# Windowed edge-count pass: low one-hots moved to GpSimd, PSUM evacuation shared between ScalarE and VectorE

A Trainium2 kernel in raw Bass, reviewed for correctness before it was run.

## The reference

~~~python
import numpy as np
import jax
import jax.numpy as jnp
def _softmax(x, axis=-1):
    return jax.nn.softmax(x, axis=axis)
def _gelu(x):
    return jax.nn.gelu(x, approximate=True)
def _silu(x):
    return jax.nn.silu(x)
def _sigmoid(x):
    return jax.nn.sigmoid(x)
def _layernorm(x, axis=-1, eps=1e-05):
    m = jnp.mean(x, axis=axis, keepdims=True)
    v = jnp.var(x, axis=axis, keepdims=True)
    return (x - m) / jnp.sqrt(v + eps)
def _scatter_add(tgt, idx, src, axis=0):
    return tgt.at[idx].add(src)
def _segment_sum(src, seg, n):
    return jax.ops.segment_sum(src, seg, n)
kernel_name = 'mk_gnn_preln_d2_gnn_r8_50b163'
def setup_inputs(seed: int=0):
    np.random.seed(seed)
    _w = jnp.asarray
    def _rec_inputs():
        import jax
        import jax.numpy as jnp
        _gk = jax.random.key(seed)
        x = -0.0001006 + 1 * jax.random.normal(jax.random.fold_in(_gk, 1), (12500, 96), jnp.float32)
        _s = jax.random.randint(jax.random.fold_in(_gk, 2), (200000,), 0, 12500, jnp.int32)
        _d = jax.random.randint(jax.random.fold_in(_gk, 3), (200000,), 0, 12500, jnp.int32)
        _loop = jnp.arange(12500, dtype=jnp.int32)
        src = jnp.concatenate([_s, _d, _loop])
        dst = jnp.concatenate([_d, _s, _loop])
        _o = jnp.argsort(dst, stable=True)
        src = src[_o]
        dst = dst[_o]
        edge_attr_4 = 0.000714719 + 1.00021 * jax.random.normal(jax.random.fold_in(_gk, 11), (412500, 4), jnp.float32)
        return (x, src, dst, edge_attr_4)
    x, src, dst, edge_attr_4 = _rec_inputs()
    def _L0_gnn_setup():
        import jax, jax.numpy as jnp
        import numpy as np
        EPS = 1e-05
        def _mlp(h, W, b, gamma, beta):
            h = jax.nn.relu(h @ W + b)
            mu = jnp.mean(h, axis=0)
            var = jnp.mean(jnp.square(h - mu), axis=0)
            return gamma * (h - mu) * jax.lax.rsqrt(var + EPS) + beta
        key = jax.random.key(seed)
        ks = jax.random.split(key, 10)
        N, E, C_in, C_out, E_dim = (6250, 100000, 96, 96, 4)
        x = jax.random.normal(ks[0], (N, C_in), dtype=jnp.float32)
        edge_index = jax.random.randint(ks[1], (2, E), 0, N, dtype=jnp.int64)
        edge_attr = jax.random.normal(ks[2], (E, E_dim), dtype=jnp.float32)
        s = lambda fan_in: 1.0 / np.sqrt(fan_in)
        W_node = jax.random.uniform(ks[3], (C_in, C_out), jnp.float32, -s(C_in), s(C_in))
        b_node = jnp.zeros((C_out,), jnp.float32)
        g_node = jnp.ones((C_out,), jnp.float32)
        beta_node = jnp.zeros((C_out,), jnp.float32)
        W_edge = jax.random.uniform(ks[4], (E_dim, C_out), jnp.float32, -s(E_dim), s(E_dim))
        b_edge = jnp.zeros((C_out,), jnp.float32)
        g_edge = jnp.ones((C_out,), jnp.float32)
        beta_edge = jnp.zeros((C_out,), jnp.float32)
        M_in = 2 * C_in + C_out
        W_msg = jax.random.uniform(ks[5], (M_in, C_out), jnp.float32, -s(M_in), s(M_in))
        b_msg = jnp.zeros((C_out,), jnp.float32)
        g_msg = jnp.ones((C_out,), jnp.float32)
        beta_msg = jnp.zeros((C_out,), jnp.float32)
        return dict(x=x, edge_index=edge_index, edge_attr=edge_attr, W_node=W_node, b_node=b_node, g_node=g_node, beta_node=beta_node, W_edge=W_edge, b_edge=b_edge, g_edge=g_edge, beta_edge=beta_edge, W_msg=W_msg, b_msg=b_msg, g_msg=g_msg, beta_msg=beta_msg)
    _L0_gnn_all = _L0_gnn_setup()
    _L0_gnn_in = {k: v for k, v in _L0_gnn_all.items() if k in ('W_node', 'b_node', 'g_node', 'beta_node', 'W_edge', 'b_edge', 'g_edge', 'beta_edge', 'W_msg', 'b_msg', 'g_msg', 'beta_msg')}
    del _L0_gnn_all
    def _L1_gnn_setup():
        import jax, jax.numpy as jnp
        import numpy as np
        N_NODES = 6250
        N_EDGES = 100000
        C = 96
        HID = 32
        def _gcn_conv(x, W, edge_index, n_nodes):
            src, dst = (edge_index[0], edge_index[1])
            loop = jnp.arange(n_nodes, dtype=src.dtype)
            src = jnp.concatenate([src, loop])
            dst = jnp.concatenate([dst, loop])
            deg = jax.ops.segment_sum(jnp.ones_like(dst, dtype=x.dtype), dst, num_segments=n_nodes)
            dinv = jnp.where(deg > 0, jax.lax.rsqrt(deg), 0.0)
            norm = dinv[src] * dinv[dst]
            h = x @ W
            msg = h[src] * norm[:, None]
            return jax.ops.segment_sum(msg, dst, num_segments=n_nodes)
        key = jax.random.key(seed)
        ks = jax.random.split(key, 7)
        x = jax.random.normal(ks[0], (N_NODES, C), dtype=jnp.float32)
        edge_index = jax.random.randint(ks[1], (2, N_EDGES), 0, N_NODES, dtype=jnp.int64)
        W_gcn = jax.random.normal(ks[2], (C, 3 * C), dtype=jnp.float32) / np.sqrt(C)
        W1 = jax.random.normal(ks[3], (3 * C, HID), dtype=jnp.float32) / np.sqrt(3 * C)
        b1 = jnp.zeros((HID,), dtype=jnp.float32)
        W2 = jax.random.normal(ks[4], (HID, C), dtype=jnp.float32) / np.sqrt(HID)
        b2 = jnp.zeros((C,), dtype=jnp.float32)
        return {'x': x, 'W_gcn': W_gcn, 'W1': W1, 'b1': b1, 'W2': W2, 'b2': b2, 'edge_index': edge_index}
    _L1_gnn_all = _L1_gnn_setup()
    _L1_gnn_in = {k: v for k, v in _L1_gnn_all.items() if k in ('W_gcn', 'W1', 'b1', 'W2', 'b2')}
    del _L1_gnn_all
    return {'x': x, 'src': src, 'dst': dst, 'edge_attr_4': edge_attr_4, 'L0_gnn_W_node': _L0_gnn_in['W_node'], 'L0_gnn_b_node': _L0_gnn_in['b_node'], 'L0_gnn_g_node': _L0_gnn_in['g_node'], 'L0_gnn_beta_node': _L0_gnn_in['beta_node'], 'L0_gnn_W_edge': _L0_gnn_in['W_edge'], 'L0_gnn_b_edge': _L0_gnn_in['b_edge'], 'L0_gnn_g_edge': _L0_gnn_in['g_edge'], 'L0_gnn_beta_edge': _L0_gnn_in['beta_edge'], 'L0_gnn_W_msg': _L0_gnn_in['W_msg'], 'L0_gnn_b_msg': _L0_gnn_in['b_msg'], 'L0_gnn_g_msg': _L0_gnn_in['g_msg'], 'L0_gnn_beta_msg': _L0_gnn_in['beta_msg'], 'L1_gnn_W_gcn': _L1_gnn_in['W_gcn'], 'L1_gnn_W1': _L1_gnn_in['W1'], 'L1_gnn_b1': _L1_gnn_in['b1'], 'L1_gnn_W2': _L1_gnn_in['W2'], 'L1_gnn_b2': _L1_gnn_in['b2']}
def reference(x, src, dst, edge_attr_4, L0_gnn_W_node, L0_gnn_b_node, L0_gnn_g_node, L0_gnn_beta_node, L0_gnn_W_edge, L0_gnn_b_edge, L0_gnn_g_edge, L0_gnn_beta_edge, L0_gnn_W_msg, L0_gnn_b_msg, L0_gnn_g_msg, L0_gnn_beta_msg, L1_gnn_W_gcn, L1_gnn_W1, L1_gnn_b1, L1_gnn_W2, L1_gnn_b2):
    import jax
    import jax.numpy as jnp
    def _L0_gnn_ref(x, edge_index, edge_attr, W_node, b_node, g_node, beta_node, W_edge, b_edge, g_edge, beta_edge, W_msg, b_msg, g_msg, beta_msg):
        import jax, jax.numpy as jnp
        import numpy as np
        EPS = 1e-05
        def _mlp(h, W, b, gamma, beta):
            h = jax.nn.relu(h @ W + b)
            mu = jnp.mean(h, axis=0)
            var = jnp.mean(jnp.square(h - mu), axis=0)
            return gamma * (h - mu) * jax.lax.rsqrt(var + EPS) + beta
        node_feat = _mlp(x, W_node, b_node, g_node, beta_node)
        edge_feat = _mlp(edge_attr, W_edge, b_edge, g_edge, beta_edge)
        row, col = (edge_index[0], edge_index[1])
        message = jnp.concatenate([x[row], x[col], edge_feat], axis=1)
        message = _mlp(message, W_msg, b_msg, g_msg, beta_msg)
        agg = jax.ops.segment_sum(message, col, num_segments=node_feat.shape[0])
        return agg + node_feat
    def _L1_gnn_ref(x, W_gcn, W1, b1, W2, b2, edge_index):
        import jax, jax.numpy as jnp
        import numpy as np
        N_NODES = 6250
        N_EDGES = 100000
        C = 96
        HID = 32
        def _gcn_conv(x, W, edge_index, n_nodes):
            src, dst = (edge_index[0], edge_index[1])
            loop = jnp.arange(n_nodes, dtype=src.dtype)
            src = jnp.concatenate([src, loop])
            dst = jnp.concatenate([dst, loop])
            deg = jax.ops.segment_sum(jnp.ones_like(dst, dtype=x.dtype), dst, num_segments=n_nodes)
            dinv = jnp.where(deg > 0, jax.lax.rsqrt(deg), 0.0)
            norm = dinv[src] * dinv[dst]
            h = x @ W
            msg = h[src] * norm[:, None]
            return jax.ops.segment_sum(msg, dst, num_segments=n_nodes)
        n_nodes = x.shape[0]
        features = _gcn_conv(x, W_gcn, edge_index, n_nodes)
        update = jax.nn.relu(features @ W1 + b1) @ W2 + b2
        return x + update
    edge_index = jnp.stack([src, dst])
    h = jnp.maximum(_layernorm(x, axis=-1), 0.0)
    x = x + _L0_gnn_ref(h, edge_index, edge_attr_4, L0_gnn_W_node, L0_gnn_b_node, L0_gnn_g_node, L0_gnn_beta_node, L0_gnn_W_edge, L0_gnn_b_edge, L0_gnn_g_edge, L0_gnn_beta_edge, L0_gnn_W_msg, L0_gnn_b_msg, L0_gnn_g_msg, L0_gnn_beta_msg)
    h = jnp.maximum(_layernorm(x, axis=-1), 0.0)
    x = x + _L1_gnn_ref(h, L1_gnn_W_gcn, L1_gnn_W1, L1_gnn_b1, L1_gnn_W2, L1_gnn_b2, edge_index)
    return x
_drawn_inputs = setup_inputs
def setup_inputs(seed=0):
    import zlib
    import numpy as np
    out = dict(_drawn_inputs(seed))
    spreads = {'L0_gnn_b_node': (0.0, 0.711),
     'L0_gnn_g_node': (1.0, 0.6),
     'L0_gnn_beta_node': (0.0, 0.8),
     'L0_gnn_b_edge': (0.0, 0.1),
     'L0_gnn_g_edge': (1.0, 0.2),
     'L0_gnn_beta_edge': (0.0, 0.274),
     'L0_gnn_b_msg': (0.0, 0.1),
     'L0_gnn_g_msg': (1.0, 0.2),
     'L0_gnn_beta_msg': (0.0, 0.1),
     'L1_gnn_b1': (0.0, 0.8),
     'L1_gnn_b2': (0.0, 0.8)}
    factors = {'L1_gnn_W_gcn': 3.392, 'L1_gnn_W1': 4.523, 'L1_gnn_W2': 2.795}
    for name, (base, spread) in spreads.items():
        noise = np.random.default_rng([zlib.crc32(name.encode()), seed]).standard_normal(out[name].shape)
        drawn = base * np.exp(spread * noise) if base else spread * noise
        out[name] = jnp.asarray(drawn.astype(out[name].dtype))
    for name, factor in factors.items():
        out[name] = (out[name] * factor).astype(out[name].dtype)
    return out
~~~

## The kernel before

This version passed the check below.

Parts that the change does not touch are left out, as marked.

~~~python
import concourse.bass as bass
from concourse import mybir
from contextlib import ExitStack
FP32 = mybir.dt.float32
BF16 = mybir.dt.bfloat16
F16 = mybir.dt.float16
I32 = mybir.dt.int32
ALU = mybir.AluOpType
ACT = mybir.ActivationFunctionType
AX = mybir.AxisListType.X
RMAX = bass.bass_isa.ReduceOp.max
RADD = bass.bass_isa.ReduceOp.add
C = 96
KE = 4
H = 32
P = 128
TILE = 128
SUP = 4
ES = TILE * SUP
W = P - C
CH = 512
CT = CH // P
PARTS = 3
KR = PARTS * PARTS * KE
EPS = 1e-5
SPILL = 6
GT = 21
SLOT = 6
QS = GT * SLOT
NEG = -1e30
class Dims:
    def __init__(self, n, e):
# ... lines 33 to 39 left out
        self.T = self.S * SUP
        self.NG = -(-self.SV * SUP // GT)
        self.TD = GT * self.NG
class Signal:
    def __init__(self, handle, ahead):
# ... lines 45 to 49 left out
class Turns:
    def __init__(self, count, unroll, plain=None):
        self.count, self.unroll = count, unroll
        self.loops = (count if plain is None else plain) // unroll
    def earlier(self, i, k, n):
        return i + (k - n) // self.unroll, (k - n) % self.unroll
    def absent(self, i, k):
        return isinstance(i, int) and not 0 <= self.unroll * i + k < self.count
    def run(self, engine, step, lag):
        for k in range(self.count + lag):
            step(k // self.unroll, k % self.unroll)
def gnn_kernel(nc, d, a, out):
    N, E, NP, NT, NCH, SV, S, EP, T = d.N, d.E, d.NP, d.NT, d.NCH, d.SV, d.S, d.EP, d.T
    NG, TD = d.NG, d.TD
    ctx = ExitStack()
    with ctx:
        ctx.enter_context(nc.allow_non_contiguous_dma(reason="short rows of node tables and parameters"))
        def sb(name, shape, dt=FP32):
            return ctx.enter_context(nc.sbuf_tensor(name, shape, dt))
        stage_sems = []
        def sem(name):
            stage_sems.append(nc.alloc_semaphore(name))
# ... lines 72 to 78 left out
        turn = nc.alloc_semaphore("turn")
        def dram(name, shape, dt=FP32):
            return nc.dram_tensor(name, shape, dt, kind="Internal").ap()
# ... lines 82 to 87 left out
        NSPILL = SV // SPILL
# ... lines 89 to 97 left out
        ident = sb("ident", [P, P])
        iota_p = sb("iota_p", [P, P])
        iota_w = iota_p[:, 0:W]
        pcol = sb("pcol", [P, 1])
        ones = sb("ones", [P, P])
# ... lines 103 to 115 left out
        B_NODE, G_NODE, T_NODE, B_EDGE, G_EDGE, T_EDGE, G_MSG, T_MSG = range(8)
# ... lines 117 to 141 left out
        psum = ctx.enter_context(nc.psum_tensor("psum", [P, 8 * 512], FP32))
# ... lines 143 to 149 left out
        NPC = 4 * nodes.loops
        AC = KE * EP // P // NPC
# ... lines 152 to 184 left out
        SH = S // 2
        NH = NT // 2
        dflat = dstrel[:, :, :].rearrange("p s t -> p (s t)")
        dst_tiles = a["dst_row"][:, 0:TD * TILE]
        NR = 7
        RB = TD // NR
        rel_first = psum[:, 512:(1 + NR) * 512].rearrange("p (b f) -> p b f", f=512)[:, :, 0:RB]
        rep_g = rhs[0:GT, :, :].rearrange("p a b -> p (a b)")[:, 0:P]
        pre_f = pre[:, :, :, :].rearrange("p k t c -> p (k t c)")
        gt_i = pre_f[0:GT, 0:NG].bitcast(I32)
        gt_f = pre_f[0:GT, NG:2 * NG + 1]
        slotcol = pre_f[:, 2 * NG + 1:2 * NG + 2]
        slots_chk = sT[:, 0:TD]
        with nc.Block() as block:
            @block.sync
            def _(sp):
                sp.dma_start(dst_i[:, :], a["dst"]).then_inc(l_dst, 16)
                sp.dma_start(we_f, a["W_edge"]).then_inc(l_we, 16)
                sp.dma_start(gbase_i[:, :], dst_tiles.rearrange("o (g e) -> o g e", e=GT * TILE)[:, :, 0]).then_inc(l_gb, 16)
                sp.dma_start(gt_i, dst_tiles.rearrange("o (g j e) -> j (o g) e", j=GT, e=TILE)[:, :, 0]).then_inc(l_gb, 16)
                for h in range(2):
                    sp.dma_start(x_all[:, h * NH:(h + 1) * NH, :], a["x"][:, h * NH:(h + 1) * NH, :]).then_inc(l_x[h], 16)
# ... lines 207 to 233 left out
            def _(g):
# ... lines 235 to 237 left out
                g.affine_select(out=ident[:, :], in_=ident[:, :], compare_op=ALU.not_equal, fill=1.0,
                                base=0, pattern=[[-1, P]], channel_multiplier=1).then_inc(c_pool, 1)
                g.iota(iota_p[:, :], [[1, P]], base=0, channel_multiplier=0,
                       allow_small_or_imprecise_dtypes=True).then_inc(c_pool, 1)
                g.iota(pcol[:, :], [[0, 1]], base=-C, channel_multiplier=1,
# ... lines 243 to 254 left out
                g.memset(limits[:, 0:1], float(W - 1)).then_inc(c_pool, 1)
                g.memset(limits[:, 2:3], float(SLOT - 1)).then_inc(c_pool, 1)
                g.memset(limits[:, 4:5], float(P - 1)).then_inc(c_pool, 1)
                g.affine_select(out=rep_g, in_=rep_g, compare_op=ALU.is_ge, fill=0.0,
                                base=0, pattern=[[1, P]], channel_multiplier=-SLOT).then_inc(c_pool, 1)
                g.wait_ge(c_pool, 18)
                g.affine_select(out=rep_g, in_=rep_g, compare_op=ALU.is_ge, fill=0.0,
                                base=SLOT - 1, pattern=[[-1, P]], channel_multiplier=SLOT).then_inc(c_pool, 1)
                for h in range(2):
                    t = slice(h * NH, (h + 1) * NH)
# ... lines 265 to 283 left out
            def _(dve):
# ... lines 285 to 302 left out
                for h in range(2):
                    dve.wait_ge(base_mm, h + 1)
                    s = slice(h * SH, (h + 1) * SH)
                    link(dve.tensor_scalar(winid[:, s], bank[h][:, 0:SH], pcol[:, :], None, ALU.add))
                    link(dve.tensor_tensor(dstrel[:, s, :], dst3[:, s, :],
                                           bank[h][:, 0:SH].unsqueeze(2).to_broadcast([P, SH, SUP]), ALU.subtract))
# ... lines 309 to 311 left out
                dve.wait_ge(l_gb, 32)
                dve.tensor_scalar(rep_g[0:1, :], rep_g[0:1, :], -1.0, None, ALU.add).then_inc(gb_ok, 1)
                dve.tensor_copy(gt_f[:, 0:NG], gt_i).then_inc(gb_ok, 1)
                for h in range(2):
                    t = slice(h * NH, (h + 1) * NH)
                    dve.wait_ge(l_x[h], 16)
                    link(dve.tensor_reduce(mean[:, t], x_all[:, t, :], AX, ALU.add))
                    dve.tensor_scalar(mean[:, t], mean[:, t], 1.0 / C, None, ALU.mult).then_inc(mean_ok, 1)
                dve.wait_ge(rel_mm, NR)
                link(dve.tensor_tensor(slots_chk.rearrange("p (b f) -> p b f", f=RB),
                                       dflat[:, 0:TD].rearrange("p (b f) -> p b f", f=RB), rel_first, ALU.subtract))
                dve.tensor_reduce(flag_f[:, 2:3], slots_chk, AX, ALU.max).then_inc(viol_ok, 1)
                dve.tensor_reduce(flag_f[:, 3:4], slots_chk, AX, ALU.min, negate=True).then_inc(viol_ok, 1)
                dve.wait_ge(gb_mm, 1)
                link(dve.scalar_tensor_tensor(slotcol, bank[0][:, NG:NG + 1], -float(SLOT), pcol[:, :], ALU.mult, ALU.add))
                link(dve.tensor_scalar(slotcol, slotcol, float(C), None, ALU.add))
                link(dve.tensor_scalar(grel[:, :], bank[0][:, 0:NG], slotcol, None, ALU.add))
                dve.tensor_reduce(flag_f[0:QS, 4:5], grel[0:QS, :], AX, ALU.max).then_inc(viol_ok, 1)
                dve.tensor_reduce(flag_f[0:QS, 5:6], grel[0:QS, :], AX, ALU.min, negate=True).then_inc(viol_ok, 1)
# ... lines 331 to 372 left out
        NSTAT = -(-N // CH)
# ... lines 374 to 382 left out
        def piece_part0(act, i, k):
# ... lines 384 to 387 left out
            act.wait_ge(o_split.sem, o_split.at(c - 4))
            act.activation(parts[:, 0, k, :], araw[:, k % 2, :], ACT.Copy).then_inc(split_0.sem, 1)
        def piece_rest1(g, i, k):
            if pieces.absent(i, k):
# ... lines 392 to 396 left out
        def piece_part1(act, i, k):
            if pieces.absent(i, k):
                return
            act.wait_ge(rest_1.sem, rest_1.at(4 * i + k))
            act.activation(parts[:, 1, k, :], ares[:, k, :], ACT.Copy).then_inc(split_1.sem, 1)
        def piece_rest2(g, i, k):
            if pieces.absent(i, k):
# ... lines 404 to 407 left out
        def piece_part2(act, i, k):
            if pieces.absent(i, k):
                return
            act.wait_ge(rest_2.sem, rest_2.at(4 * i + k))
            act.activation(parts[:, 2, k, :], ares[:, k, :], ACT.Copy).then_inc(split_2.sem, 1)
        def piece_store(sp, i, k):
            if pieces.absent(i, k):
# ... lines 415 to 442 left out
        def node_copy(act, i, k):
# ... lines 444 to 447 left out
            act.wait_ge(n_ab.sem, n_ab.at(c - 2))
            act.activation(lhs[0:C, k % 2, :], bank[k % 2][0:C, :], ACT.Copy).then_inc(n_hT.sem, 1)
        def node_products(pe, i, k):
            if nodes.absent(i, k):
# ... lines 452 to 573 left out
        HG = SPILL // 2
        EG = 4 * SPILL
        NQ = EG // HG
        NB = 4
        NX = EG // SPILL
# ... lines 579 to 582 left out
        ITER = (SV - 1) // EG
# ... lines 584 to 594 left out
        SREST = SV - ITER * EG
        with nc.Block() as block:
# ... lines 597 to 604 left out
            def spill_indices(act, i, j):
                n = NX * i + j
                act.wait_ge(x_out.sem, x_out.at(n - NX))
                act.activation(idxb[:, j, :], src_i[:, bass.ds(n * (SPILL * SUP) + (SPILL - 1) * SUP, SUP)],
                               ACT.Copy).then_inc(x_idx.sem, 1)
            def spill_gather(g, i, j):
                n = NX * i + j
# ... lines 612 to 614 left out
                for t in range(SUP):
                    g.indirect_dma_start(gbuf[:, j, t, :], None, a_tab[:, :],
                                         bass.IndirectOffsetOnAxis(ap=idxb[:, j, t:t + 1], axis=0)).then_inc(x_land[j], 16)
            def spill_store(sp, i, j):
# ... lines 619 to 624 left out
            def spill_step(sp, i, q):
                lag = 2 if q % 2 else 3
                at_i, j = i + (q // 2 - lag) // NX, (q // 2 - lag) % NX
                if isinstance(at_i, int) and not 0 <= NX * at_i + j < NSPILL:
                    return
                (spill_store if q % 2 else spill_stored)(sp, at_i, j)
# ... lines 631 to 676 left out
            def _(act):
# ... lines 678 to 683 left out
                for k in range(0, max(SREST, (NSPILL - NX * ITER) * SPILL), 2):
                    n = NX * ITER + k // SPILL
                    if k % SPILL == 0 and n < NSPILL:
                        spill_indices(act, n // NX, n % NX)
                    if k < SREST:
# ... lines 689 to 697 left out
            def _(dve):
# ... lines 699 to 717 left out
                link(dve.tensor_tensor(col(T_E), par[:, T_EDGE:T_EDGE + 1], col(TMP2), ALU.subtract))
                link(dve.tensor_scalar(trep[0:C, :], ones[0:C, :], col(T_E), None, ALU.mult))
                for b in range(2):
                    link(dve.tensor_scalar(rhs[0:C, b, :], w3[:, :], col(S_E), None, ALU.mult))
                dve.wait_ge(cst_mm, 1)
                link(dve.tensor_copy(cstb[:, :], bank[7][:, 0:C]))
        HP = 2
# ... lines 725 to 727 left out
        MT = 2 * SPILL
# ... lines 729 to 747 left out
        def gathers(k):
            return sum(not was_spilled(q) for q in range(k % 4, k + 1, 4))
        def gathered(i, k):
            return i * (16 * SUP * gathers(MT - 4 + k % 4)) + 16 * SUP * gathers(k)
# ... lines 752 to 757 left out
        def copy_indices(act, i, k):
            if msgs.absent(i, k) or was_spilled(k):
                return
            act.wait_ge(m_pre.sem, m_pre.at(MT * i + k - 4))
            act.activation(idxb[:, k % 4, :], src_i[:, bass.ds((MT * i + k) * SUP, SUP)], ACT.Copy).then_inc(idx_ok.sem, 1)
        def gather(g, i, k):
            if msgs.absent(i, k) or was_spilled(k):
# ... lines 765 to 768 left out
            for t in range(SUP):
                g.indirect_dma_start(gbuf[:, k % 4, t, :], None, a_tab[:, :],
                                     bass.IndirectOffsetOnAxis(ap=idxb[:, k % 4, t:t + 1], axis=0)).then_inc(g_land[k % 4], 16)
        def load_spilled(sp, i, k):
            if msgs.absent(i, k) or not was_spilled(k):
                return
            sp.wait_ge(m_pre.sem, m_pre.at(MT * i + k - 4))
# ... lines 776 to 820 left out
        def onehot_T(dve, i, k):
# ... lines 822 to 826 left out
            dve.tensor_scalar(lhs[C:P, k % 2, :], dstbc[C:P, (k // HP) % 2, k % HP, :], winid[C:P, bass.ds(MT * i + k, 1)],
                              None, ALU.is_equal).then_inc(ohT_ok.sem, 1)
        def onehot(dve, i, k):
            if msgs.absent(i, k):
                return
            dve.wait_ge(s_mm.sem, s_mm.at(MT * i + k - 4))
            dve.tensor_tensor(oh[:, k % 4, :, :], iota_w.unsqueeze(1).to_broadcast([P, SUP, W]),
                              dstrel[:, bass.ds(MT * i + k, 1), :].rearrange("p s t -> p (s t)").unsqueeze(2).to_broadcast([P, SUP, W]),
                              ALU.is_equal).then_inc(oh_ok.sem, 1)
        def message_product(pe, i, k):
            if msgs.absent(i, k):
# ... lines 838 to 900 left out
        YS = 4 * P + 3 * C + 1
# ... lines 902 to 904 left out
        def general_pass(tag, messages):
# ... lines 906 to 922 left out
            VSTEPS = 12 if messages else 9
            PSTEPS = 3 if messages else 1
            ASTEPS = 3
            ninit = 5
            with nc.Block() as block:
# ... lines 928 to 949 left out
                def _(g):
# ... lines 951 to 958 left out
                    with g.Fori(0, SV * SUP) as t:
                        wait_loads(g, t)
                        g.sem_inc(turn, 1)
                        def gather_rows(j, to, tab, idx):
                            g.indirect_dma_start(to, None, tab[:, :],
                                                 bass.IndirectOffsetOnAxis(ap=idx, axis=0)).then_inc(y_gath[j], 16)
                        gather_rows(0, y_ga[:, 0:wide], table, y_is)
# ... lines 966 to 969 left out
                        g.sem_inc(turn, 1)
                        g.indirect_dma_start(s_tab[:, :], bass.IndirectOffsetOnAxis(ap=y_iw, axis=0), y_gs, None).then_inc(y_scat, 16)
                @block.vector
                def _(dve):
                    dve.wait_ge(y_init, ninit)
                    with dve.Fori(0, SV * SUP) as t:
# ... lines 976 to 981 left out
                        link(dve.tensor_copy(y_dst, y_id))
                        link(dve.tensor_scalar(y_eq, y_drow, y_dst, None, ALU.is_equal))
                        link(dve.tensor_tensor(y_both, y_eq, y_low, ALU.mult))
                        link(dve.tensor_reduce(y_rank, y_both, AX, ALU.max))
# ... lines 986 to 1001 left out
                        link(dve.tensor_tensor(y_gs, bank[2][:, 0:C + 1], y_gs, ALU.add))
                    if not messages:
                        with dve.Fori(0, NT) as t:
                            dve.wait_ge(z_tr, t + 1)
# ... lines 1006 to 1023 left out
                def _(act):
                    if messages:
# ... lines 1026 to 1033 left out
                        with act.Fori(0, NT) as t:
                            act.wait_ge(z_tr, t + 1)
                            act.activation(sT[0:C + 1, bass.ds(t * P, P)], bank[0][0:C + 1, 0:P],
                                           ACT.Copy).then_inc(z_copy, 1)
        windowed = nc.values_load(flag_i[:, :], min_val=0, max_val=1)
        m0 = sem("m0")
# ... lines 1040 to 1099 left out
        PADS = SV * ES - E
# ... lines 1101 to 1167 left out
        def layer_mean(dve, i, k):
# ... lines 1169 to 1176 left out
            dve.wait_ge(p_mean, c * 2 + 1)
            dve.tensor_scalar(mean[:, cols(c)], mean[:, cols(c)], 1.0 / C, None, ALU.mult).then_inc(p_mean, 1)
        def layer_degree(act, i, k):
            if layer.absent(i, k):
# ... lines 1181 to 1242 left out
        def layer_cols(act, i, k):
# ... lines 1244 to 1247 left out
            act.wait_ge(p_hid.sem, p_hid.at(c - 2))
            act.activation(u_cols[k], bank[2 + k][0:C + 1, :], ACT.Copy).then_inc(p_col.sem, 1)
        def layer_hidden(pe, i, k):
            if layer.absent(i, k):
# ... lines 1252 to 1260 left out
        def layer_own(act, i, k):
# ... lines 1262 to 1264 left out
            act.wait_ge(p_hid.sem, p_hid.at(c))
            act.activation(sT[0:H + 1, chunk(c)], bank[4 + k][0:H + 1, :], ACT.Copy).then_inc(p_own.sem, 1)
        def layer_t(dve, i, k):
            if layer.absent(i, k):
# ... lines 1269 to 1286 left out
        with nc.Block() as block:
# ... lines 1288 to 1299 left out
            def _(dve):
# ... lines 1301 to 1307 left out
                link(dve.tensor_reduce(col(TMP0), sT[0:C, 0:N], AX, ALU.add))
                link(dve.tensor_scalar(col(TMP0), col(TMP0), 1.0 / E, None, ALU.mult))
                link(dve.tensor_tensor(col(TMP1), col(TMP0), col(TMP0), ALU.mult))
                dve.wait_ge(q_mm, 1)
                link(dve.scalar_tensor_tensor(col(TMP2), bank[7][0:C, 0:1], 1.0 / E, col(TMP1), ALU.mult, ALU.subtract))
                dve.tensor_scalar(col(TMP2), col(TMP2), 0.0, None, ALU.max).then_inc(q_row, 1)
                dve.wait_ge(q_std, 1)
                link(dve.reciprocal(col(TMP1), col(TMP3)))
# ... lines 1316 to 1322 left out
                link(dve.tensor_copy(mix[C:C + 1, 0:C], m_row[C:C + 1, :]))
                last = sT[C:C + 1, N - 1:N]
                link(dve.tensor_scalar(last, last, -float(PADS), None, ALU.add))
                dve.memset(v1_sb[C:C + 1, :, :], 0.0).then_inc(q_lhs, 1)
                dve.wait_ge(q_lhs, 3)
                dve.wait_ge(l_x2, 16)
                for x in (p_x1, p_var, p_t):
                    x.start(dve)
                def step(i, k):
                    layer_v(dve, i, k)
                    layer_mean(dve, *layer.earlier(i, k, 1))
                    layer_variance(dve, *layer.earlier(i, k, 2))
                    layer_h2(dve, *layer.earlier(i, k, 3))
                    layer_t(dve, *layer.earlier(i, k, 5))
                layer.run(dve, step, 5)
            @block.tensor
            def _(pe):
                for t in range(SUP):
                    ins = pe.matmul(bank[7][0:C, 0:1], acc[:, t, :], ones[:, 0:1], start=(t == 0), stop=(t == SUP - 1))
                ins.then_inc(q_mm, 1)
                pe.wait_ge(q_lhs, 1)
                pe.matmul(m_row, tm_l, ident[0:C, 0:C], start=True, stop=True).then_inc(q_lhs, 1)
                pe.wait_ge(l_w5, 16 * 5)
                for j in range(3):
                    ins = pe.matmul(bank[5][0:C, 0:H], wgT[:, j, :], w1[:, j, :], start=(j == 0), stop=(j == 2))
                ins.then_inc(wc_mm, 1)
                for x in (p_mm, p_tr, p_hid):
                    x.start(pe)
                def step(i, k):
                    layer_product(pe, i, k)
                    layer_turn(pe, *layer.earlier(i, k, 4))
                    layer_hidden(pe, *layer.earlier(i, k, 5))
                layer.run(pe, step, 5)
            @block.scalar
            def _(act):
                act.wait_ge(q_row, 1)
                act.activation(aff[:, TMP3:TMP3 + 1], aff[:, TMP2:TMP2 + 1], ACT.Sqrt, bias=eps[0:C, :]).then_inc(q_std, 1)
                act.wait_ge(wc_mm, 1)
                act.activation(wc[0:C, 0:H], bank[5][0:C, 0:H], ACT.Copy)
                act.activation(wc[:, H:H + 1], ident[0:C + 1, C:C + 1], ACT.Copy)
                for x in (p_deg, p_col, p_own):
                    x.start(act)
                def step(i, k):
                    layer_v1(act, i, k)
                    layer_square(act, *layer.earlier(i, k, 2))
                    layer_std(act, *layer.earlier(i, k, 3))
                    layer_degree(act, *layer.earlier(i, k, 1))
                    layer_cols(act, *layer.earlier(i, k, 4))
                    layer_own(act, *layer.earlier(i, k, 5))
                layer.run(act, step, 5)
            @block.gpsimd
            def _(g):
                g.dma_start(wgT[:, :, :], a["W_gcn_T"].rearrange("(j p) c -> p j c", p=C)).then_inc(l_w5, 16)
                g.dma_start(w1[:, :, :], a["W1"].rearrange("(j p) h -> p j h", p=C)).then_inc(l_w5, 16)
                g.dma_start(w2[0:H, :], a["W2"]).then_inc(l_w5, 16)
                g.dma_start(w2[H:H + 1, :], a["b2"]).then_inc(l_w5, 16)
                g.dma_start(wc[C:C + 1, 0:H], a["b1"]).then_inc(l_w5, 16)
                g.wait_ge(l_w5, 16 * 5)
                def step(i, k):
                    layer_centre(g, i, k)
                    layer_rows(g, *layer.earlier(i, k, 2))
                layer.run(g, step, 2)
        end_stage()
        HI = NT
        KW = HI * SLOT
        HB = KW // 2
        key_f = dflat[:, 0:TD]
        lo_f = src_i[:, 0:TD].bitcast(FP32)
        adj = nf[:, 0:HI * P].bitcast(BF16).rearrange("p (b h s) -> p b h s", b=2, h=HI)
        hi_i = nf[:, 0:TD].bitcast(I32)
        two_i = nf[:, T:T + TD].bitcast(I32)
        hi_f = nf[:, 2 * T:2 * T + TD]
        t_f = x_flat[:, 0:NT * H].rearrange("p (t f) -> p t f", f=H)
        t3 = x_flat[:, NT * C // 2:NT * C].bitcast(BF16).rearrange("p (t f) -> p t f", f=C)
        o_key = x_flat[:, NT * H:NT * H + 3 * HB].bitcast(BF16).rearrange("p (b f) -> p b f", b=3)
        o_lo = x_flat[:, NT * H + 3 * HB:NT * H + 3 * HB + 3 * P // 2].bitcast(BF16).rearrange("p (b f) -> p b f", b=3)
        L0 = NT * H + 3 * HB + 3 * P // 2
        iota_k = x_flat[:, L0:L0 + HB].bitcast(F16)
        iota_l = x_flat[:, L0 + HB:L0 + HB + P // 2].bitcast(BF16)
        iota_f = lhs[:, :, :].rearrange("p b e -> p (b e)")[:, 0:KW]
        part = pre[:, :, 0, 0:H]
        o_slot = oh[:, 0:2, :, :].rearrange("p b t w -> p b (t w)")
        t_load = sem("t_load")
        k_iota = sem("k_iota")
        k_first = sem("k_first")
        k_v = sem("k_v")
        key_ok = sem("key_ok")
        t_part = sem("t_part")
        t_rest = sem("t_rest")
        a_zero = sem("a_zero")
        e_oh = sem("e_oh")
        a_mm = sem("a_mm")
        a_ok = sem("a_ok")
        b_mm = sem("b_mm")
        b_sum = sem("b_sum")
        w_mm = sem("w_mm")
        w_add = sem("w_add")
        BJ = 4
        BPER = [-(-HI * (j + 1) // (GT - BJ)) - -(-HI * j // (GT - BJ)) for j in range(GT - BJ)]
        def ps_a(n):
            return psum[:, (n % 3) * 1024:(n % 3) * 1024 + 1024].rearrange("p (b f) -> p b f", b=2)[:, :, 0:HB]
        def ps_b(g):
            return bank[6][:, (g % 2) * P:(g % 2) * P + C]
        def ps_w(g):
            return bank[7][0:H, (g % 2) * P:(g % 2) * P + P]
        def edge_onehots(dve, n):
            if n >= 3:
                dve.wait_ge(a_mm, n - 2)
            dve.tensor_scalar(o_key[:, n % 3, :], iota_k, key_f[:, n:n + 1], None, ALU.is_equal)
            dve.tensor_scalar(o_lo[:, n % 3, :], iota_l, lo_f[:, n:n + 1], None, ALU.is_equal).then_inc(e_oh, 1)
        def tile_counts(pe, n):
            pe.wait_ge(e_oh, n + 1)
            if n >= 3:
                pe.wait_ge(a_ok, n - 2)
            for b in range(2):
                ins = pe.matmul(ps_a(n)[:, b, :], o_lo[:, n % 3, :], o_key[:, n % 3, b * HB:(b + 1) * HB],
                                start=True, stop=True)
            ins.then_inc(a_mm, 1)
        def keep_counts(act, n):
            g, j = n // GT, n % GT
            act.wait_ge(a_mm, n + 1)
            if j == 0 and g >= 2:
                act.wait_ge(b_mm, g - 1)
            act.activation(adj[:, g % 2, :, j * SLOT:(j + 1) * SLOT].rearrange("p (b h) s -> p b h s", b=2),
                           ps_a(n).rearrange("p b (h s) -> p b h s", s=SLOT), ACT.Copy).then_inc(a_ok, 1)
        def group_sums(pe, g, q):
            if q == 0:
                if g == 0:
                    pe.wait_ge(a_zero, 2)
                    pe.wait_ge(t_rest, 2)
                pe.wait_ge(a_ok, GT * (g + 1))
                if g >= 1:
                    pe.wait_ge(b_sum, 2 * g)
            for h in range(sum(BPER[:q]), sum(BPER[:q + 1])):
                ins = pe.matmul(ps_b(g), adj[:, g % 2, h, :], t3[:, h, :], start=(h == 0), stop=(h == HI - 1))
            if q == GT - BJ - 1:
                ins.then_inc(b_mm, 1)
        def group_parts(dve, g):
            dve.wait_ge(b_mm, g + 1)
            if g >= 2:
                dve.wait_ge(w_mm, g - 1)
            dve.tensor_reduce(part[:, g % 2, :], ps_b(g).rearrange("p (i c) -> p c i", i=PARTS), AX, ALU.add).then_inc(b_sum, 1)
            dve.tensor_scalar(o_slot[:, g % 2, :], iota_p[:, :], grel[:, g:g + 1], None, ALU.is_equal).then_inc(b_sum, 1)
        def group_place(pe, g):
            pe.wait_ge(b_sum, 2 * g + 2)
            if g >= 1:
                pe.wait_ge(w_add, g)
            pe.matmul(ps_w(g), part[:, g % 2, :], o_slot[:, g % 2, :], start=True, stop=True).then_inc(w_mm, 1)
        def group_add(dve, g):
            base = dve.value_load(gbase_i[:, g:g + 1], min_val=0, max_val=N - 1)
            dve.wait_ge(w_mm, g + 1)
            if g >= 1:
                dve.wait_ge(w_add, g)
            nodes_of = sT[0:H, bass.ds(base, P)]
            dve.tensor_tensor(nodes_of, nodes_of, ps_w(g), ALU.add).then_inc(w_add, 1)
        with nc.If(windowed):
            with nc.Block() as block:
                @block.sync
                def _(sp):
                    sp.dma_start(t_f.rearrange("p (c k) f -> p c k f", k=CT),
                                 t_tab.rearrange("(c p k) f -> p c k f", k=CT, p=P)).then_inc(t_load, 16)
                    sp.wait_ge(t_load, 16)
                @block.gpsimd
                def _(g):
                    g.iota(iota_f, [[1, KW]], base=0, channel_multiplier=0,
                           allow_small_or_imprecise_dtypes=True).then_inc(k_iota, 1)
                    g.wait_ge(key_ok, 1)
                    for b in range(2):
                        g.memset(adj[:, b, :, QS:P], 0.0).then_inc(a_zero, 1)
                @block.tensor
                def _(pe):
                    for b in range(NR):
                        ins = pe.matmul(bank[1 + b][:, 0:RB], ones[0:1, :], dflat[0:1, b * RB:(b + 1) * RB],
                                        start=True, stop=True)
                    ins.then_inc(k_first, 1)
                    for g in range(NG + 2):
                        for j in range(GT):
                            if g < NG:
                                tile_counts(pe, g * GT + j)
                            if 1 <= g <= NG and j >= BJ:
                                group_sums(pe, g - 1, j - BJ)
                            if g >= 2 and j == 6:
                                group_place(pe, g - 2)
                @block.scalar
                def _(act):
                    act.wait_ge(t_load, 16)
                    act.activation(t3[:, :, 0:H], t_f, ACT.Copy).then_inc(t_part, 1)
                    act.wait_ge(t_rest, 1)
                    act.activation(t3[:, :, H:2 * H], t_f, ACT.Copy).then_inc(t_part, 1)
                    for n in range(TD):
                        keep_counts(act, n)
                @block.vector
                def _(dve):
                    n = [0]
                    def link(ins):
                        n[0] += 1
                        ins.then_inc(k_v, 1)
                        dve.wait_ge(k_v, n[0])
                    dve.wait_ge(k_first, 1)
                    link(dve.tensor_tensor(key_f.rearrange("p (b f) -> p b f", f=RB),
                                           key_f.rearrange("p (b f) -> p b f", f=RB), rel_first, ALU.subtract))
                    link(dve.tensor_scalar(hi_i, src_i[:, 0:TD], 9, 2, ALU.logical_shift_right, ALU.logical_shift_left))
                    link(dve.tensor_scalar(two_i, src_i[:, 0:TD], 3, None, ALU.bitwise_and))
                    link(dve.tensor_tensor(hi_f, hi_i, two_i, ALU.add))
                    link(dve.scalar_tensor_tensor(key_f, hi_f, float(SLOT), key_f, ALU.mult, ALU.add))
                    link(dve.tensor_scalar(two_i, src_i[:, 0:TD], 2, P - 1, ALU.logical_shift_right, ALU.bitwise_and))
                    dve.tensor_copy(lo_f, two_i).then_inc(key_ok, 1)
                    dve.wait_ge(key_ok, 1)
                    dve.wait_ge(k_iota, 1)
                    link(dve.tensor_copy(iota_k, iota_f))
                    link(dve.tensor_copy(iota_l, iota_p[:, :]))
                    dve.wait_ge(t_part, 1)
                    dve.tensor_tensor(t_f, t_f, t3[:, :, 0:H], ALU.subtract).then_inc(t_rest, 1)
                    dve.wait_ge(t_part, 2)
                    dve.tensor_tensor(t3[:, :, 2 * H:3 * H], t_f, t3[:, :, H:2 * H], ALU.subtract).then_inc(t_rest, 1)
                    for g in range(NG + 2):
                        for j in range(GT):
                            if g < NG:
                                edge_onehots(dve, g * GT + j)
                            if g >= 2 and j == 2:
                                group_parts(dve, g - 2)
                            if g >= 2 and j == 12:
                                group_add(dve, g - 2)
        with nc.Else():
            general_pass("_g", False)
        end_stage()
        z_sb = g_flat[0:H + 1, 0:2 * CH].rearrange("p (b n) -> p b n", b=2)
        o_sb = sq
        final = Turns(NCH, 2)
        RC = 5
        l_res = [sem(f"l_res{q}") for q in range(NCH // RC)]
        f_zr = signal("f_zr", 2)
        f_o = signal("f_o", 2)
        f_out = signal("f_out", 2)
        f_st = signal("f_st", 2)
        o_out = [sem("o_out0"), sem("o_out1")]
        def final_relu(act, i, k):
            if final.absent(i, k):
                return
            c = 2 * i + k
            act.wait_ge(f_o.sem, f_o.at(c - 2))
            act.activation(z_sb[:, k, :], sT[0:H + 1, chunk(c)], ACT.Relu).then_inc(f_zr.sem, 1)
        def final_product(pe, i, k):
            if final.absent(i, k):
                return
            c = 2 * i + k
            pe.wait_ge(f_zr.sem, f_zr.at(c))
            pe.wait_ge(f_out.sem, f_out.at(c - 2))
            for t in range(CT):
                ins = pe.matmul(ps_chunk(4 + k)[:, t, :], every(z_sb[:, k, :], t), w2[:, :], start=True, stop=True)
            ins.then_inc(f_o.sem, 1)
        def final_output(dve, i, k):
            if final.absent(i, k):
                return
            c = 2 * i + k
            if c % RC == 0:
                dve.wait_ge(l_res[c // RC], 16)
            dve.wait_ge(f_o.sem, f_o.at(c))
            dve.wait_ge(f_st.sem, f_st.at(c - 2))
            for t in range(CT):
                n = c * CT + t
                ins = dve.scalar_tensor_tensor(o_sb[:, k, t, :], ps_chunk(4 + k)[:, t, :], dinv[:, n:n + 1],
                                               x_all[:, n:n + 1, :].rearrange("p t c -> p (t c)"),
                                               ALU.mult, ALU.add)
            ins.then_inc(f_out.sem, 1)
        def final_store(sp, i, k):
            if final.absent(i, k):
                return
            c = 2 * i + k
            sp.wait_ge(f_out.sem, f_out.at(c))
            sp.dma_start(out[:, cols(c), :], o_sb[:, k, :, :]).then_inc(o_out[k], 16)
        def final_stored(sp, i, k):
            if final.absent(i, k):
                return
            sp.wait_ge(o_out[k], i * 16 + 16)
            sp.sem_inc(f_st.sem, 1)
        with nc.Block() as block:
            @block.tensor
            def _(pe):
                f_o.start(pe)
                def step(i, k):
                    final_product(pe, i, k)
                final.run(pe, step, 0)
            @block.scalar
            def _(act):
                f_zr.start(act)
                def step(i, k):
                    final_relu(act, i, k)
                final.run(act, step, 0)
            @block.vector
            def _(dve):
                f_out.start(dve)
                def step(i, k):
                    final_output(dve, i, k)
                final.run(dve, step, 0)
            @block.sync
            def _(sp):
                for q in range(NCH // RC):
                    t = slice(q * RC * CT, (q + 1) * RC * CT)
                    sp.dma_start(x_all[:, t, :], resid[:, t, :]).then_inc(l_res[q], 16)
                f_st.start(sp)
                def step(i, k):
                    final_store(sp, i, k)
                    final_stored(sp, *final.earlier(i, k, 1))
# ... lines 1627 to 1659 left out
def build(nc, d, arrays):
    a = {k: nc.dram_tensor(k, v.shape, mybir.dt.from_np(v.dtype), kind="ExternalInput").ap() for k, v in arrays.items()}
    out = nc.dram_tensor("out_0_dram", (P, d.NT, C), FP32, kind="ExternalOutput").ap()
# ... lines 1663 to 1676 left out
~~~

## The change

The windowed aggregation builds two one-hot matrices per edge tile, multiplies them on TensorE and copies the counts out of PSUM into `adj`. The change balances that pipeline. GpSimd now builds the small `o_lo` one-hot, and VectorE, thus relieved, evacuates one tile in seven (`n % 7 == 3`) while ScalarE keeps the other six. New semaphores `l_iota`, `l_oh` and `v_ok` carry the hand-offs, and `kept_by_dve` divides the expected evacuation counts between `v_ok` and `a_ok`.

~~~diff
--- before.py
+++ after.py
@@ -1404,16 +1404,19 @@
         o_slot = oh[:, 0:2, :, :].rearrange("p b t w -> p b (t w)")
         t_load = sem("t_load")
         k_iota = sem("k_iota")
         k_first = sem("k_first")
+        l_iota = sem("l_iota")
         k_v = sem("k_v")
         key_ok = sem("key_ok")
         t_part = sem("t_part")
         t_rest = sem("t_rest")
         a_zero = sem("a_zero")
         e_oh = sem("e_oh")
         a_mm = sem("a_mm")
         a_ok = sem("a_ok")
+        v_ok = sem("v_ok")
+        l_oh = sem("l_oh")
         b_mm = sem("b_mm")
         b_sum = sem("b_sum")
         w_mm = sem("w_mm")
         w_add = sem("w_add")
@@ -1424,34 +1427,58 @@
         def ps_b(g):
             return bank[6][:, (g % 2) * P:(g % 2) * P + C]
         def ps_w(g):
             return bank[7][0:H, (g % 2) * P:(g % 2) * P + P]
-        def edge_onehots(dve, n):
+        def on_dve(n):
+            return n % 7 == 3
+        def kept_by_dve(n):
+            return (n + 4) // 7
+        def key_onehot(dve, n):
             if n >= 3:
                 dve.wait_ge(a_mm, n - 2)
-            dve.tensor_scalar(o_key[:, n % 3, :], iota_k, key_f[:, n:n + 1], None, ALU.is_equal)
-            dve.tensor_scalar(o_lo[:, n % 3, :], iota_l, lo_f[:, n:n + 1], None, ALU.is_equal).then_inc(e_oh, 1)
+            dve.tensor_scalar(o_key[:, n % 3, :], iota_k, key_f[:, n:n + 1], None, ALU.is_equal).then_inc(e_oh, 1)
+        def low_onehot(g, n):
+            if n >= 3:
+                g.wait_ge(a_mm, n - 2)
+            g.tensor_scalar(o_lo[:, n % 3, :], iota_l, lo_f[:, n:n + 1], None, ALU.is_equal).then_inc(l_oh, 1)
         def tile_counts(pe, n):
+            pe.wait_ge(l_oh, n + 1)
             pe.wait_ge(e_oh, n + 1)
-            if n >= 3:
-                pe.wait_ge(a_ok, n - 2)
+            if n >= 3 and on_dve(n - 3):
+                pe.wait_ge(v_ok, kept_by_dve(n - 2))
+            elif n >= 3:
+                pe.wait_ge(a_ok, n - 2 - kept_by_dve(n - 2))
             for b in range(2):
                 ins = pe.matmul(ps_a(n)[:, b, :], o_lo[:, n % 3, :], o_key[:, n % 3, b * HB:(b + 1) * HB],
                                 start=True, stop=True)
             ins.then_inc(a_mm, 1)
+        def counts_to_keep(n):
+            g, j = n // GT, n % GT
+            return (adj[:, g % 2, :, j * SLOT:(j + 1) * SLOT].rearrange("p (b h) s -> p b h s", b=2),
+                    ps_a(n).rearrange("p b (h s) -> p b h s", s=SLOT))
         def keep_counts(act, n):
-            g, j = n // GT, n % GT
+            if on_dve(n):
+                return
             act.wait_ge(a_mm, n + 1)
-            if j == 0 and g >= 2:
-                act.wait_ge(b_mm, g - 1)
-            act.activation(adj[:, g % 2, :, j * SLOT:(j + 1) * SLOT].rearrange("p (b h) s -> p b h s", b=2),
-                           ps_a(n).rearrange("p b (h s) -> p b h s", s=SLOT), ACT.Copy).then_inc(a_ok, 1)
+            if n >= 2 * GT and n % GT in (0, 1):
+                act.wait_ge(b_mm, n // GT - 1)
+            kept, counts = counts_to_keep(n)
+            act.activation(kept, counts, ACT.Copy).then_inc(a_ok, 1)
+        def keep_counts_too(dve, n):
+            if not on_dve(n):
+                return
+            dve.wait_ge(a_mm, n + 1)
+            if n >= 2 * GT:
+                dve.wait_ge(b_mm, n // GT - 1)
+            kept, counts = counts_to_keep(n)
+            dve.tensor_copy(kept, counts).then_inc(v_ok, 1)
         def group_sums(pe, g, q):
             if q == 0:
                 if g == 0:
                     pe.wait_ge(a_zero, 2)
                     pe.wait_ge(t_rest, 2)
-                pe.wait_ge(a_ok, GT * (g + 1))
+                pe.wait_ge(v_ok, kept_by_dve(GT * (g + 1)))
+                pe.wait_ge(a_ok, GT * (g + 1) - kept_by_dve(GT * (g + 1)))
                 if g >= 1:
                     pe.wait_ge(b_sum, 2 * g)
             for h in range(sum(BPER[:q]), sum(BPER[:q + 1])):
                 ins = pe.matmul(ps_b(g), adj[:, g % 2, h, :], t3[:, h, :], start=(h == 0), stop=(h == HI - 1))
@@ -1488,8 +1515,11 @@
                            allow_small_or_imprecise_dtypes=True).then_inc(k_iota, 1)
                     g.wait_ge(key_ok, 1)
                     for b in range(2):
                         g.memset(adj[:, b, :, QS:P], 0.0).then_inc(a_zero, 1)
+                    g.wait_ge(l_iota, 1)
+                    for n in range(TD):
+                        low_onehot(g, n)
                 @block.tensor
                 def _(pe):
                     for b in range(NR):
                         ins = pe.matmul(bank[1 + b][:, 0:RB], ones[0:1, :], dflat[0:1, b * RB:(b + 1) * RB],
@@ -1529,17 +1559,19 @@
                     dve.tensor_copy(lo_f, two_i).then_inc(key_ok, 1)
                     dve.wait_ge(key_ok, 1)
                     dve.wait_ge(k_iota, 1)
                     link(dve.tensor_copy(iota_k, iota_f))
-                    link(dve.tensor_copy(iota_l, iota_p[:, :]))
+                    dve.tensor_copy(iota_l, iota_p[:, :]).then_inc(l_iota, 1)
                     dve.wait_ge(t_part, 1)
                     dve.tensor_tensor(t_f, t_f, t3[:, :, 0:H], ALU.subtract).then_inc(t_rest, 1)
                     dve.wait_ge(t_part, 2)
                     dve.tensor_tensor(t3[:, :, 2 * H:3 * H], t_f, t3[:, :, H:2 * H], ALU.subtract).then_inc(t_rest, 1)
                     for g in range(NG + 2):
                         for j in range(GT):
                             if g < NG:
-                                edge_onehots(dve, g * GT + j)
+                                key_onehot(dve, g * GT + j)
+                            if 0 <= g * GT + j - 2 < TD:
+                                keep_counts_too(dve, g * GT + j - 2)
                             if g >= 2 and j == 2:
                                 group_parts(dve, g - 2)
                             if g >= 2 and j == 12:
                                 group_add(dve, g - 2)
~~~

## The check

The check is the build for the chip, then a run in the instruction-level simulator with its race detector on. The run must end, and the outputs must be finite and agree with the reference within bounds. The ways it can end:

A. it passes
B. a data race: two accesses to the same memory (SBUF, PSUM or DRAM) that nothing orders, a PSUM bank conflict among them
C. a semaphore race: a wait that different increments can meet, or an increment or clear that is not ordered with a wait and can change what the wait sees
D. deadlock or hang: instructions wait on each other for ever, whether the build finds the cycle, the simulator stops, or the run times out
E. NaN or inf turns up in an output or on the way
F. wrong values: finite, but they differ from the reference by more than the check allows
G. a read of memory that was never written or still holds another tile's data, or an access out of bounds
H. the build refuses the kernel: no space, an operand or instruction that the hardware rules do not allow, or a check of the builder such as low-precision accumulation
I. the chip stops the program with an error

## The review, before the run

**Least trusted place: the PSUM reuse guard in `tile_counts`.** `ps_a(n)` rotates over three bank pairs, so the matmuls of tile n overwrite tile n-3. TensorE must first know that tile n-3 was copied out.

If tile n-3 went to ScalarE, the guard is `pe.wait_ge(a_ok, n - 2 - kept_by_dve(n - 2))`. For this, `kept_by_dve(m)` must be the number of x < m with x % 7 == 3, which is (m+3)//7. The code returns `(n + 4) // 7`, which already counts m itself when m % 7 == 3.

Worked values for the guard:
- n=4: m=2, kept 0, waits `a_ok >= 2`. Tiles 0 and 1 are done, and tile 1 is the one needed. Right.
- n=5: m=3, kept (7)//7 = 1, waits `a_ok >= 2`. Tile 2 is needed, which is the third ScalarE copy, so the wait should be 3. Short by one.
- n=6: tile 3 is VectorE's, waits `v_ok >= kept_by_dve(4)` = 1. Right.
- n=7: m=5, kept 1, waits `a_ok >= 4`. Tiles 0, 1, 2, 4. Right.

In general, tile 7a+5 waits for 6a+2 where 6a+3 is needed. It repeats the wait already met by tile 7a+4.

**Does anything else order ScalarE's read of tile 7a+2 before TensorE's write of tile 7a+5?**
- `l_oh` and `e_oh`: `low_onehot(7a+5)` and `key_onehot(7a+5)` wait only for `a_mm >= 7a+3`, the same event that starts ScalarE's copy.
- `v_ok`: VectorE does not wait on `a_ok`, and it issues `keep_counts_too(7a+3)` only after `key_onehot(7a+5)`.
- `group_sums` waits for all of the previous group only. `b_sum` and `w_add` come from VectorE.

Nothing does. ScalarE reads 600 columns of a bank pair while TensorE may write the same pair. In time this is likely too: the short wait is met when ScalarE has only finished tile 7a+1. The Trainium skill's PSUM page says such a pair in one bank and quadrant is a collision that the chip does not arbitrate. The race detector should report it first, as early as tile 5.

**Checked and safe:**
- `group_sums` counts: GT*(g+1) = 21(g+1) gives 3(g+1) for `v_ok` and 18(g+1) for `a_ok`. Multiples of 7 do not meet the rounding fault.
- VectorE-kept tiles: tile 7a+6 waits `v_ok >= a+1`, which is exact.
- `o_lo` and `o_key` reuse: each writer waits `a_mm >= n-2`, so tile n-3 has been consumed. TensorE waits for both `l_oh` and `e_oh` at n+1.
- `lo_f` on GpSimd is covered by `g.wait_ge(key_ok, 1)`, and `iota_l` by `g.wait_ge(l_iota, 1)`. Dropping `link` there leaves no VectorE reader of `iota_l`.
- `adj` reuse: both evacuators wait `b_mm >= g-1` from group 2 on. The ScalarE wait at j=1 is redundant. The two engines write disjoint j columns.
- `adj` over the `hi_i`/`two_i`/`hi_f` scratch: VectorE waits on `key_ok` before the loop, and the rest follows through the one-hots.
- The tail: `0 <= g * GT + j - 2 < TD` runs two steps into g = NG, so every VectorE tile is kept.
- Deadlock: `keep_counts_too(n-2)` follows `key_onehot(n)`, so TensorE has what tile n-2 needs. `group_parts` and `group_add` keep their places. No cycle was found.
- Each new semaphore has one incrementing engine, so no wait can be met by mixed increments.
- Operands: the copy has three free dims (2, 50, 6) on each side, fp32 PSUM to bf16 SBUF. GpSimd touches only SBUF.
- Numerics: `is_equal` and the copy's cast to bf16 are unchanged by the choice of engine.

The remaining doubt is whether the builder accepts the GpSimd `tensor_scalar` with a bf16 input and an fp32 pointer scalar.

Chances: A 4%, B 87%, C 1%, D 2%, E 0%, F 2%, G 1%, H 3%, I 0%.

Forecast: B

## The result

The version failed with a data race.

~~~text
PsumBankConflict: PSUM bank conflict (core 0): PE WRITE(psum) and the earlier Activation READ(psum) both use PSUM bank 4, partitions 0-31, and nothing orders them: the earlier instruction is Activation instruction #3912 and engine PE is only synchronized with Activation instructions through #3911. Two engines may not access one 2048-byte PSUM bank within the same 32-partition quadrant at the same time, reads included and whether or not their bytes overlap (here partitions 0-127 on Activation and 0-127 on PE): the bank is one single-ported RAM per partition and the hardware does not arbitrate. On trn2 the NEFF runs to completion and NRT reports TRAINIUM_NC_ERROR_TYPE_PSUM_COLLISION (NRT_EXEC_COMPLETED_WITH_ERR, code 1004), a colliding read can return corrupted data and a colliding Activation or DVE write is mostly dropped; measured for every pairing of a PE write, an Activation read or write and a DVE read or write in one block, clean across quadrants and across banks. Order the two with a semaphore wait, or put them on different banks. (neuron-cc's scheduler fences such pairs, in a pass concourse does not run; Tile serializes the accesses to each PSUM bank.)
Prior Instruction I-125940 : ACT Activation wait:S[a_mm]>=3 out=[dt.bfloat16@nf_set+12:[[25728, 128], [128, 100], [1, 6]]] in=[dt.float32@psum_set+2048:[[4096, 128], [512, 2], [1, 300]], 0, 1, 0] func=ActivationFunctionType.Copy  update:S[a_ok]++1
Current Instruction I-93463 :  PE Matmult wait:S[a_ok]>=2 out=[dt.float32@psum_set+2048:[[4096, 128], [1, 300]]] in=[dt.bfloat16@x_all_set+7600:[[19200, 128], [1, 300]], dt.bfloat16@x_all_set+8456:[[19200, 128], [1, 128]]] start_tensor_calc=True stop_tensor_calc=True tile_size=(128, 128) tile_position=(0, 0) 
~~~

## The repair

A later version passed the same check. Against the failing version:

~~~diff
--- before.py
+++ after.py
@@ -1425,19 +1425,19 @@
         def ps_a(n):
             return psum[:, (n % 3) * 1024:(n % 3) * 1024 + 1024].rearrange("p (b f) -> p b f", b=2)[:, :, 0:HB]
         def ps_b(g):
             return bank[6][:, (g % 2) * P:(g % 2) * P + C]
         def ps_w(g):
             return bank[7][0:H, (g % 2) * P:(g % 2) * P + P]
         def on_dve(n):
             return n % 7 == 3
         def kept_by_dve(n):
-            return (n + 4) // 7
+            return (n + 3) // 7
         def key_onehot(dve, n):
             if n >= 3:
                 dve.wait_ge(a_mm, n - 2)
             dve.tensor_scalar(o_key[:, n % 3, :], iota_k, key_f[:, n:n + 1], None, ALU.is_equal).then_inc(e_oh, 1)
         def low_onehot(g, n):
             if n >= 3:
                 g.wait_ge(a_mm, n - 2)
             g.tensor_scalar(o_lo[:, n % 3, :], iota_l, lo_f[:, n:n + 1], None, ALU.is_equal).then_inc(l_oh, 1)
         def tile_counts(pe, n):
~~~

## Why

**The fault is a count that is one too high, in the helper that splits the evacuation counts between two semaphores.** `ps_a(n)` rotates over three bank pairs through `(n % 3) * 1024`, so tile n writes the banks that tile n-3 used. Before it does, TensorE must know that tile n-3 was copied out.

When ScalarE copied tile n-3, the guard is `pe.wait_ge(a_ok, n - 2 - kept_by_dve(n - 2))`. For this to be right, `kept_by_dve(m)` has to give the number of tiles x < m with `x % 7 == 3`. That number is `(m + 3) // 7`.

The failing version has `return (n + 4) // 7`. It differs only when m % 7 == 3, where it counts tile m itself, which is not below m.

**Arithmetic at tile 5:**
- m = 3, and the helper gives (3 + 4) // 7 = 1.
- The wait is `a_ok >= 3 - 1 = 2`.
- Tiles 0, 1 and 2 all belong to ScalarE, so tile 2's copy is the third increment. The wait should be 3.

In general, tile 7a+5 waits for 6a+2 where 6a+3 is needed. Since `TD = GT * NG` is a multiple of 7, this holds for one tile in every seven.

**The message matches this trip field by field:**
- The earlier instruction is a ScalarE copy with `wait:S[a_mm]>=3`, which is `act.wait_ge(a_mm, n + 1)` at n = 2.
- Its output offset is 12, which is `j * SLOT` with j = 2.
- Its input starts at `psum_set+2048`, in fp32 elements. That is 2 * 1024, or bank 4, which belongs to n % 3 == 2.
- The later instruction is a Matmult with `wait:S[a_ok]>=2` and the same start, 2048. Tile 4 also waits for 2, but it writes at 1024, so the matmul is tile 5's, with b = 0.
- PE is synchronized through Activation #3911 while the reader is #3912, which is a shortfall of one.

Nothing else orders the pair. Both one-hots of tile 5 wait for `a_mm >= 3`, the same event that releases ScalarE's copy of tile 2. VectorE and GpSimd do not wait on `a_ok` in this loop. `group_sums` waits only for whole groups that ended earlier.

**The repair changes one line, to `return (n + 3) // 7`, and it cures the fault.** At tile 5 the helper now gives 6 // 7 = 0 and the wait becomes `a_ok >= 3`. At tile 7a+5 it becomes 6a+3, so TensorE waits for exactly the copy whose banks it overwrites. The order is real and the checker is not merely silenced.

The other uses of the helper keep their values:
- Tile 7a+6 asks `kept_by_dve(7a+4)`, which is a+1 under both formulas.
- `group_sums` asks for 21(g+1), which gives 3(g+1) under both.

The move of `o_lo` to GpSimd, the semaphores `l_oh` and `l_iota`, the VectorE copy and the `b_mm` waits are not at fault. They are unchanged in the version that passed.

**Not settled:** the message reports a missing order. It does not show that the two accesses overlapped in simulated time, nor whether the outputs would have been wrong.

## On a chip

Yes, if the matmul and the copy overlap in time. By the Trainium skill's page "PSUM — Partial Sum Buffer", a TensorE write against a ScalarE read of one bank and quadrant raises `PSUM_COLLISION`, ends with status 1004 and can return wrong data to the reader. The code adds a second harm: with `start=True` the matmul overwrites counts that ScalarE may not have copied yet, though no chip run shows how often the timing permits either.

## The review in hindsight

The review was right in letter, line and tile. The deciding step was to state what the helper must mean, "the number of x < m with x % 7 == 3, which is (m+3)//7", and then to evaluate the guard at successive tiles until n=5 came out "Short by one."

The second step that mattered was asking whether anything else ordered the pair. It found that the one-hot writers of tile 7a+5 wait for the same `a_mm` value that starts ScalarE's copy, so they give no indirect order.

It also separated the uses that hide the fault. Multiples of 21 and the `v_ok` waits give the same number under either formula, and the repair leaves those waits as they were.

One sentence went beyond its evidence: "In time this is likely too". No engine durations were worked out, and the tool reported only that the order was missing. The doubt it kept about the GpSimd `tensor_scalar` with a bf16 input is answered by the repaired version, which keeps that instruction and passed.

## What to carry to other kernels

When work that one engine did is split over two engines by a modulus, each with its own semaphore, each wait on the old semaphore becomes a count of one engine's share, and, where nothing else orders the two shares, a wait that relied on both needs a count on each semaphore. Write down whether the counting helper includes its argument, and evaluate it at every residue of the modulus, above all at the residue that switches engines. A check at whole periods is not enough: here the group waits at multiples of 21 were right while the PSUM reuse wait at one tile in seven was one short.
